# A change to a kernel

A Trainium2 kernel in Tile for eight cores. Each change is traced through the code before it is run; then its result is given, and at the end why.

## The inputs

From the reference program:

~~~python
kernel_name = 'mk_xattn_ffn_d1_seqx_r8_b92c80'
~~~

The reference program's inputs, by name, type and shape, before any split over the cores:

~~~text
x: bfloat16 [64, 64, 256]
ctx_2048: bfloat16 [64, 64, 256]
L0_xattn_Wq: bfloat16 [256, 256]
L0_xattn_Wk: bfloat16 [64, 256]
L0_xattn_Wv: bfloat16 [64, 256]
L0_xattn_Wfc: bfloat16 [256, 256]
L0_xattn_bfc: bfloat16 [256]
L0_ffn_gate_w: bfloat16 [8, 256]
L0_ffn_w1: bfloat16 [8, 256, 352]
L0_ffn_w2: bfloat16 [8, 176, 256]
L0_ffn_sw1: bfloat16 [176, 256]
L0_ffn_sw2: bfloat16 [176, 256]
L0_ffn_sw3: bfloat16 [256, 176]
~~~

## The kernel

This version passes the check below. Lines that stand in the diff are not repeated here, as marked.

~~~python
# ... lines 1 to 7 stand in the diff
BF16 = mybir.dt.bfloat16
U32 = mybir.dt.uint32
# ... lines 10 to 15 stand in the diff
    return {"x": sh, "ctx_2048": sh}
def kernel(tc, ins, outs):
# ... lines 18 to 42 stand in the diff
        ident = cp.tile([128, 128], BF16, name="ident")
        fc = cp.tile([128, 16], F32, name="fc")
        wq = wp.tile([128, 2, 256], BF16, name="wq")
        wkv = wp.tile([128, 256], BF16, name="wkv")
        wfc = wp.tile([128, 2, 256], BF16, name="wfc")
        bfc = cp.tile([128, 256], BF16, name="bfc")
        gw = wp.tile([8, 256], BF16, name="gw")
        swa = wp.tile([128, 2, 256], BF16, name="swa")
        swb = wp.tile([112, 256], BF16, name="swb")
# ... lines 52 to 336 stand in the diff
    n = 0
    for r in range(1, 8):
        s = logical_to_physical_core_id(base + r, arm.node_id_4)
        n += bin(get_dma_mask_from_physical(s, d)).count("1")
    return n
~~~

## The check

Each version is built for the chip and then run in the instruction-level simulator with its race detector on. The run must end, and the outputs must be finite and agree with the reference within bounds. A version can fail by a data race, a semaphore race, a deadlock, NaN or inf, wrong values, a read of memory that it has not written, or a refusal by the build. The simulator fills memory that was never written with NaN and refuses most reads of bytes that still belong to an earlier tile. Tile gives a tile its slot at its first write; tiles of one tag take their slots in the order in which the code first writes them, while other ready work may be reordered; a deadlock over slots is found when the kernel is built.

## Change 1, to the kernel above

~~~diff
--- before.py
+++ after.py
@@ -1,7 +1,7 @@
+import contextlib
 import numpy as np
 import ml_dtypes
 import concourse.bass as bass
-import concourse.tile as tile
 from concourse import mybir
 from concourse.libnrt import logical_to_physical_core_id, PhysicalAddress, get_dma_mask_from_physical
 F32 = mybir.dt.float32
@@ -10,6 +10,7 @@
 ALU = mybir.AluOpType
 ACT = mybir.ActivationFunctionType
 AX = mybir.AxisListType
+ENG = mybir.EngineType
 EPS = 1e-5
 def input_shard_spec():
     sh = (("core_a", "core_b", "hbm"), None, None)
@@ -18,25 +19,23 @@
     nc = tc.nc
     out = outs[0]
     V, S, T, G = nc.vector, nc.scalar, nc.tensor, nc.gpsimd
-    ident_np = np.eye(128, dtype=ml_dtypes.bfloat16)
     p = np.arange(128)
     f32c = np.zeros((128, 16), np.float32)
     for j in range(4):
         f32c[:, j] = ((p % 32) // 8 == j)
     f32c[:, 4:12] = np.arange(8)[None, :]
-    ident_d = nc.inline_tensor(ident_np, "ident_c")
+    ident_d = nc.inline_tensor(np.eye(128, dtype=ml_dtypes.bfloat16), "ident_c")
     f32c_d = nc.inline_tensor(f32c, "f32_c")
-    import contextlib
     with contextlib.ExitStack() as es:
         cp = es.enter_context(tc.tile_pool(name="cp", bufs=1))
         wp = es.enter_context(tc.tile_pool(name="wp", bufs=1))
         ap_ = es.enter_context(tc.tile_pool(name="ap", bufs=1))
         hp_ = es.enter_context(tc.tile_pool(name="hp", bufs=2))
         ps = es.enter_context(tc.tile_pool(name="ps", bufs=1, space=bass.MemoryType.PSUM))
-        def big(name):
-            return ps.tile([128, 2, 512], F32, name=name, tag="big", bufs=3)
-        def mm(name, shape=(128, 512), dt=F32):
-            return ps.tile(list(shape), dt, name=name, tag="mm", bufs=2)
+        def bs(name, shape=(128, 512), dt=F32):
+            return ps.tile(list(shape), dt, name=name, tag="s", bufs=6)
+        def bm(name, shape=(128, 512), dt=F32):
+            return ps.tile(list(shape), dt, name=name, tag="m", bufs=2)
         recv = [ap_.tile([128, 8, 256], BF16, name=f"recv{c}") for c in range(4)]
         xs = ap_.tile([128, 4, 256], BF16, name="xs")
         cs = ap_.tile([128, 4, 256], BF16, name="cs")
@@ -52,285 +51,477 @@
         sw3 = wp.tile([128, 2, 176], BF16, name="sw3")
         w1 = wp.tile([128, 8, 2, 352], BF16, name="w1")
         w2 = wp.tile([128, 11, 256], BF16, name="w2")
+        w1p = wp.tile([128, 2, 2, 11, 8, 16], BF16, name="w1p")
         xv = ins["x"].rearrange("(c b) s d -> (b s) c d", b=2)
         cv = ins["ctx_2048"].rearrange("(c b) s d -> (b s) c d", b=2)
-        nc.sync.dma_start(out=xs[:], in_=xv)
-        nc.scalar.dma_start(out=cs[:], in_=cv)
-        nc.sync.dma_start(out=wq[:], in_=ins["L0_xattn_Wq"].rearrange("(t p) i -> p t i", p=128))
+        es.enter_context(tc.manual_schedule(engines={ENG.PE, ENG.Activation, ENG.DVE, ENG.Pool, ENG.SP}))
+        nc.sync.dma_start(out=xs[:, 0, :], in_=xv[:, 0, :])
         nc.scalar.dma_start(out=ident[:], in_=ident_d[:, :])
+        nc.scalar.dma_start(out=cs[:, 0, :], in_=cv[:, 0, :])
         nc.sync.dma_start(out=wkv[0:64, :], in_=ins["L0_xattn_Wk"][:, :])
         nc.sync.dma_start(out=wkv[64:128, :], in_=ins["L0_xattn_Wv"][:, :])
+        nc.scalar.dma_start(out=wq[:], in_=ins["L0_xattn_Wq"].rearrange("(t p) i -> p t i", p=128))
+        nc.sync.dma_start(out=xs[:, 1, :], in_=xv[:, 1, :])
+        nc.scalar.dma_start(out=cs[:, 1, :], in_=cv[:, 1, :])
+        nc.sync.dma_start(out=xs[:, 2:4, :], in_=xv[:, 2:4, :])
+        nc.sync.dma_start(out=cs[:, 2:4, :], in_=cv[:, 2:4, :])
+        nc.sync.dma_start(out=wfc[:], in_=ins["L0_xattn_Wfc"].rearrange("(t p) i -> p t i", p=128))
+        S.preload_act_table(ACT.Exp)
         nc.gpsimd.dma_start(out=fc[:], in_=f32c_d[:, :])
-        nc.sync.dma_start(out=wfc[:], in_=ins["L0_xattn_Wfc"].rearrange("(t p) i -> p t i", p=128))
+        nc.gpsimd.dma_start(out=gw[:], in_=ins["L0_ffn_gate_w"][:, :])
         nc.gpsimd.dma_start(out=bfc[:], in_=ins["L0_xattn_bfc"][:].unsqueeze(0).broadcast_to([128, 256]))
-        nc.gpsimd.dma_start(out=gw[:], in_=ins["L0_ffn_gate_w"][:, :])
+        for e in range(0, 8, 2):
+            nc.sync.dma_start(out=w1[:, e:e + 2].rearrange("p e k n -> p (e k) n"),
+                              in_=ins["L0_ffn_w1"][e:e + 2].rearrange("e (k p) n -> p (e k) n", p=128))
+        nc.sync.dma_start(out=w2[:].rearrange("p t h -> p (t h)"),
+                          in_=ins["L0_ffn_w2"].rearrange("e (i t) h -> (e i) (t h)", t=11))
         nc.sync.dma_start(out=swa[:, 0, :], in_=ins["L0_ffn_sw1"][0:128, :])
         nc.sync.dma_start(out=swa[:, 1, :], in_=ins["L0_ffn_sw2"][0:128, :])
+        nc.sync.dma_start(out=sw3[:], in_=ins["L0_ffn_sw3"].rearrange("(t p) i -> p t i", p=128))
+        nhalf = cp.tile([128, 4], F32, name="nhalf")
+        avg = cp.tile([128, 128], BF16, name="avg")
+        nones = cp.tile([128, 128], BF16, name="nones")
+        G.memset(nhalf[:], -0.5)
+        vbd = ap_.tile([128, 8, 8, 2, 9], BF16, name="vbd")
+        G.memset(vbd[:], 0.0)
+        for jp in range(2):
+            G.memset(vbd[64 * jp:64 * jp + 64, :, :, jp, 8:9], 1.0)
+        G.memset(avg[:], 1.0 / 128)
+        G.memset(nones[:], -1.0)
         G.memset(swb[:], 0.0)
         nc.gpsimd.dma_start(out=swb[0:48, :], in_=ins["L0_ffn_sw1"][128:176, :])
         nc.gpsimd.dma_start(out=swb[64:112, :], in_=ins["L0_ffn_sw2"][128:176, :])
-        nc.sync.dma_start(out=sw3[:], in_=ins["L0_ffn_sw3"].rearrange("(t p) i -> p t i", p=128))
-        for e in range(8):
-            nc.sync.dma_start(out=w1[:, e], in_=ins["L0_ffn_w1"][e].rearrange("(t p) n -> p t n", p=128))
-            nc.sync.dma_start(
-                out=w2[16 * e:16 * e + 16],
-                in_=ins["L0_ffn_w2"][e].rearrange("(t i) h -> i t h", i=16))
-        w1p = wp.tile([128, 2, 2, 11, 8, 16], BF16, name="w1p")
-        for e in range(8):
-            for k in range(2):
-                G.tensor_copy(w1p[:, k, :, :, e, :], w1[:, e, k, :].rearrange("p (w t i) -> p w t i", w=2, t=11))
-        nhalf = cp.tile([128, 4], F32, name="nhalf")
-        ec = cp.tile([128, 4, 8], F32, name="ec")
-        G.memset(nhalf[:], -0.5)
-        G.memset(ec[:], float(np.e))
-        vbd = ap_.tile([128, 4, 8, 18], BF16, name="vbd")
-        G.memset(vbd[:], 0.0)
-        G.memset(vbd[0:64, :, :, 8:9], 1.0)
-        G.memset(vbd[64:128, :, :, 17:18], 1.0)
-        S.preload_act_table(ACT.Exp)
         with tc.collective(
             replica_groups=[list(range(8))], shared_outs=[r[:] for r in recv], sems=4
         ) as cc:
-            def layernorm(c, src, dst):
-                st = hp_.tile([128, 6], F32, name="st")
-                mv = hp_.tile([128, 2], F32, name="mv")
-                ve = hp_.tile([128, 1], F32, name="ve")
-                rs = hp_.tile([128, 1], F32, name="rs")
-                V.bn_stats(out=st[:], in_=src)
-                V.bn_aggr(out=mv[:], in_=st[:])
-                G.tensor_scalar_add(ve[:], mv[:, 1:2], EPS)
-                G.tensor_tensor(out=rs[:], in0=ve[:], in1=nhalf[:, 0:1], op=ALU.pow)
-                V.tensor_scalar(out=dst, in0=src, scalar1=mv[:, 0:1], scalar2=rs[:],
+            mv1 = ap_.tile([128, 4, 2], F32, name="mv1")
+            mv2 = ap_.tile([128, 4, 2], F32, name="mv2")
+            rs1 = ap_.tile([128, 4], F32, name="rs1")
+            rs2 = ap_.tile([128, 4], F32, name="rs2")
+            def stats(c0, c1, src, mv, rs):
+                for c in range(c0, c1):
+                    st = hp_.tile([128, 6], F32, name="st")
+                    V.bn_stats(out=st[:], in_=src[:, c, :])
+                    V.bn_aggr(out=mv[:, c, :], in_=st[:])
+                ve = hp_.tile([128, c1 - c0], F32, name="ve")
+                V.tensor_scalar_add(ve[:], mv[:, c0:c1, 1], EPS)
+                G.tensor_tensor(out=rs[:, c0:c1], in0=ve[:], in1=nhalf[:, 0:c1 - c0], op=ALU.pow)
+            def norm(c, src, dst, mv, rs):
+                V.tensor_scalar(out=dst[:, c, :], in0=src[:, c, :], scalar1=mv[:, c, 0:1], scalar2=rs[:, c:c + 1],
                                 op0=ALU.subtract, op1=ALU.mult)
-            def tr4(dst_aps, pieces, name, eng):
-                pt = mm(name, (128, 1024), BF16)
-                for (off, in_ap, k, m) in pieces:
-                    T.transpose(pt[0:m, off:off + k], in_ap, ident[0:k, 0:k])
-                for (dst, srcf) in dst_aps:
-                    if eng == "s":
-                        S.copy(dst, srcf(pt))
-                    else:
-                        V.tensor_copy(dst, srcf(pt))
             ctxT = ap_.tile([128, 2, 512], BF16, name="ctxT")
-            tr4([(ctxT[:], lambda pt: pt[:, 0:1024].rearrange("p (k t) -> p k t", k=2))],
-                [(k * 512 + c * 128, cs[:, c, k * 128:(k + 1) * 128], 128, 128)
-                 for c in range(4) for k in range(2)], "pctx", "s")
-            wqT = wp.tile([128, 2, 256], BF16, name="wqT")
-            tr4([(wqT[:], lambda pt: pt[:, 0:512].rearrange("p (k o) -> p k o", k=2))],
-                [(k * 256 + o * 128, wq[:, o, k * 128:(k + 1) * 128], 128, 128)
-                 for o in range(2) for k in range(2)], "pwq", "v")
+            kT = ap_.tile([128, 2, 512], BF16, name="kT")
+            km = ap_.tile([128, 2, 8, 4, 64], BF16, name="km")
+            xn = ap_.tile([128, 4, 256], BF16, name="xn")
+            xnT = ap_.tile([128, 2, 512], BF16, name="xnT")
+            xT = ap_.tile([128, 2, 512], BF16, name="xT")
+            qT = ap_.tile([128, 2, 512], BF16, name="qT")
             wkT = wp.tile([128, 2, 8, 4, 8], BF16, name="wkT")
             wvT = wp.tile([128, 2, 64], BF16, name="wvT")
-            pkv = mm("pkv", (128, 2, 128), BF16)
-            for k in range(2):
-                T.transpose(pkv[:, k, :], wkv[:, k * 128:(k + 1) * 128], ident[:])
-            for k in range(2):
-                V.tensor_copy(wkT[:, k], pkv[:, k, 0:64].rearrange("p (g d) -> p g d", g=8)
-                              .unsqueeze(2).broadcast_to([128, 8, 4, 8]))
-            V.tensor_copy(wvT[:], pkv[:, :, 64:128])
-            xn = ap_.tile([128, 4, 256], BF16, name="xn")
-            xnT = ap_.tile([128, 2, 512], BF16, name="xnT")
-            for c in range(4):
-                layernorm(c, xs[:, c, :], xn[:, c, :])
-            for h in range(2):
-                pt = mm(f"pxn", (128, 2, 256), BF16)
-                for c2 in range(2):
-                    c = 2 * h + c2
+            wqT = wp.tile([128, 2, 256], BF16, name="wqT")
+            def transp(pt, src, c0, c1):
+                for c in range(c0, c1):
                     for k in range(2):
-                        T.transpose(pt[:, k, c2 * 128:(c2 + 1) * 128], xn[:, c, k * 128:(k + 1) * 128], ident[:])
-                V.tensor_copy(xnT[:, :, h * 256:(h + 1) * 256], pt[:])
-            kT = ap_.tile([128, 2, 512], BF16, name="kT")
-            for t in range(2):
-                pk = mm("pk")
-                for k in range(2):
-                    T.matmul(pk[:], lhsT=wkT[:, k, 4 * t:4 * t + 4].rearrange("p a b c -> p (a b c)"),
-                             rhs=ctxT[:, k, :], start=(k == 0), stop=(k == 1))
-                S.copy(kT[:, t, :], pk[:])
-            pv = mm("pv", (128, 4, 64))
-            for c in range(4):
-                for k in range(2):
-                    T.matmul(pv[:, c, :], lhsT=ctxT[:, k, c * 128:(c + 1) * 128], rhs=wvT[:, k, :],
-                             start=(k == 0), stop=(k == 1))
-            for b in range(2):
-                V.tensor_copy(vbd[64 * b:64 * b + 64, :, :, 9 * b:9 * b + 8],
-                              pv[64 * b:64 * b + 64].rearrange("p c (g d) -> p c g d", g=8))
-            qT = ap_.tile([128, 2, 512], BF16, name="qT")
-            qm = ap_.tile([128, 2, 4, 512], BF16, name="qm")
-            for h in range(2):
-                pq = mm("pq", (128, 2, 256))
+                        T.transpose(pt[:, k, (c - c0) * 128:(c - c0 + 1) * 128],
+                                    src[:, c, k * 128:(k + 1) * 128], ident[:])
+            def ctx_t(c0, c1):
+                n = (c1 - c0) * 128
+                pt = bs("pctx", (128, 2, n), BF16)
+                transp(pt, cs, c0, c1)
+                S.copy(ctxT[:, :, c0 * 128:c1 * 128], pt[:])
+            def kproj(c0, c1):
+                n = (c1 - c0) * 128
+                sl = slice(c0 * 128, c1 * 128)
+                pk = bs("pk", (128, 2, n))
                 for t in range(2):
                     for k in range(2):
-                        T.matmul(pq[:, t, :], lhsT=wqT[:, k, t * 128:(t + 1) * 128],
-                                 rhs=xnT[:, k, h * 256:(h + 1) * 256], start=(k == 0), stop=(k == 1))
-                S.copy(qT[:, :, h * 256:(h + 1) * 256], pq[:])
-                for j in range(4):
-                    for t in range(2):
-                        eng = V if t == 0 else G
-                        eng.tensor_scalar_mul(qm[:, t, j, h * 256:(h + 1) * 256],
-                                              qT[:, t, h * 256:(h + 1) * 256], fc[:, j:j + 1])
-            xb = ap_.tile([128, 4, 256], F32, name="xb")
-            G.tensor_tensor(out=xb[:], in0=xs[:], in1=bfc[:].unsqueeze(1).broadcast_to([128, 4, 256]), op=ALU.add)
-            wfcT = wp.tile([128, 2, 256], BF16, name="wfcT")
-            wfp = wp.tile([128, 2, 2, 128], BF16, name="wfp")
-            for o in range(2):
-                G.tensor_copy(wfp[:, o].rearrange("p h (a d) -> p h a d", d=8),
-                              wfc[:, o].rearrange("p (a h d) -> p h a d", h=2, d=8))
-            tr4([(wfcT[:], lambda pt: pt[:, 0:512].rearrange("p (k o) -> p k o", k=2))],
-                [(h * 256 + o * 128, wfp[:, o, h, :], 128, 128)
-                 for o in range(2) for h in range(2)], "pwfc", "v")
+                        T.matmul(pk[:, t, :], lhsT=wkT[:, k, 4 * t:4 * t + 4].rearrange("p a b c -> p (a b c)"),
+                                 rhs=ctxT[:, k, sl], start=(k == 0), stop=(k == 1))
+                S.copy(kT[:, :, sl], pk[:])
+                nb = 2 * (c1 - c0)
+                for t in range(2):
+                    for j in range(4):
+                        V.tensor_scalar_mul(km[:, t, 2 * c0:2 * c1, j, :],
+                                            kT[:, t, sl].rearrange("p (b q) -> p b q", b=nb), fc[:, j:j + 1])
+            def vproj(c0, c1):
+                nb = 2 * (c1 - c0)
+                pv = bs("pv", (128, nb, 64))
+                for b in range(nb):
+                    tok = c0 * 128 + b * 64
+                    for jp in range(2):
+                        for k in range(2):
+                            T.matmul(pv[64 * jp:64 * jp + 64, b, :], lhsT=ctxT[:, k, tok:tok + 64],
+                                     rhs=wvT[:, k, :], start=(k == 0), stop=(k == 1))
+                for jp in range(2):
+                    V.tensor_copy(vbd[64 * jp:64 * jp + 64, 2 * c0:2 * c1, :, jp, 0:8],
+                                  pv[64 * jp:64 * jp + 64].rearrange("p b (g d) -> p b g d", g=8))
+            def xn_t(c0, c1):
+                n = (c1 - c0) * 128
+                pt = bs("pxn", (128, 2, n), BF16)
+                transp(pt, xn, c0, c1)
+                V.tensor_copy(xnT[:, :, c0 * 128:c1 * 128], pt[:])
+            def qproj(c0, c1):
+                n = (c1 - c0) * 128
+                sl = slice(c0 * 128, c1 * 128)
+                pq = bs("pq", (128, 2, n))
+                for t in range(2):
+                    for k in range(2):
+                        T.matmul(pq[:, t, :], lhsT=wqT[:, k, t * 128:(t + 1) * 128], rhs=xnT[:, k, sl],
+                                 start=(k == 0), stop=(k == 1))
+                S.copy(qT[:, :, sl], pq[:])
+            def x_t(c0, c1, eng):
+                n = (c1 - c0) * 128
+                pt = bm("pxT", (128, 2, n), BF16)
+                transp(pt, xs, c0, c1)
+                eng(xT[:, :, c0 * 128:c1 * 128], pt[:])
             isq = 1.0 / float(np.sqrt(8.0))
+            PT = ap_.tile([128, 4, 4, 2, 2, 2, 64], BF16, name="PT")
+            rec = ap_.tile([128, 4, 32], F32, name="rec")
             x2 = ap_.tile([128, 4, 256], F32, name="x2")
             x2n = ap_.tile([128, 4, 256], BF16, name="x2n")
             x2nT = ap_.tile([128, 2, 512], BF16, name="x2nT")
-            for c in range(4):
-                PT = hp_.tile([128, 4, 2, 4, 64], BF16, name="PT")
-                for half in range(2):
-                    sc = big("sc")
-                    scv = sc[:].rearrange("p r (t j q) -> p r t j q", t=2, j=4)
-                    for t in range(2):
-                        for rr in range(2):
-                            r = 2 * half + rr
-                            for b in range(2):
+            tl = ap_.tile([128, 4, 8], F32, name="tl")
+            wfcT = wp.tile([128, 2, 256], BF16, name="wfcT")
+            gT = wp.tile([128, 2, 8], BF16, name="gT")
+            bfcT = wp.tile([128, 2, 128], BF16, name="bfcT")
+            gwh = wp.tile([128, 2, 8], BF16, name="gwh")
+            gwl = wp.tile([128, 2, 8], BF16, name="gwl")
+            sgn = wp.tile([128, 8], F32, name="sgn")
+            sc = {}
+            def scores(units):
+                for u in units:
+                    sc[u] = bs("sc", (128, 2, 2, 2, 64))
+                for t in range(2):
+                    for jh in range(2):
+                        for b in range(2):
+                            for u in units:
+                                c, r = divmod(u, 4)
                                 tok = c * 128 + b * 64
-                                T.matmul(scv[64 * b:64 * b + 64, rr, t],
-                                         lhsT=kT[32 * r:32 * r + 32, t, tok:tok + 64],
-                                         rhs=qm[32 * r:32 * r + 32, t, :, tok:tok + 64],
-                                         start=True, stop=True)
-                    S.activation(PT[:, 2 * half:2 * half + 2].rearrange("p r t j q -> p r (t j q)"), sc[:], ACT.Exp, scale=isq)
-                po = mm("po", (128, 8, 2, 2, 9))
+                                T.matmul(sc[u][:, t, jh, b, :],
+                                         lhsT=km[32 * r:32 * r + 32, t, 2 * c + b, 2 * jh:2 * jh + 2, :].rearrange("p j q -> p (j q)"),
+                                         rhs=qT[32 * r:32 * r + 32, t, tok:tok + 64], start=True, stop=True)
+            def exps(units):
+                for u in units:
+                    c, r = divmod(u, 4)
+                    S.activation(PT[:, c, r].rearrange("p t jh b q -> p (t jh b q)"),
+                                 sc[u][:].rearrange("p t jh b q -> p (t jh b q)"), ACT.Exp, scale=isq)
+            st_ = {}
+            def pvs(c):
+                po = bm("po", (128, 8, 2, 2, 9))
                 for g in range(8):
                     for jh in range(2):
-                        T.matmul(po[:, g, jh],
-                                 lhsT=PT[:, g % 4, g // 4, 2 * jh:2 * jh + 2, :].rearrange("p j q -> p (j q)"),
-                                 rhs=vbd[:, c, g, :], start=True, stop=True)
-                rec = hp_.tile([128, 16, 2], F32, name="rec")
-                pov = po[:].rearrange("p g jh b e -> p (g jh) b e")
-                V.reciprocal(rec[:], pov[:, :, :, 8])
-                ao = hp_.tile([128, 2, 16, 8], BF16, name="ao")
-                V.tensor_tensor(out=ao[:].rearrange("p b a d -> p a b d"), in0=pov[:, :, :, 0:8],
-                                in1=rec[:].unsqueeze(3).broadcast_to([128, 16, 2, 8]), op=ALU.mult)
-                pa = mm("pa", (128, 2, 128), BF16)
-                for b in range(2):
-                    T.transpose(pa[:, b, :], ao[:, b].rearrange("p a d -> p (a d)"), ident[:])
-                aT = hp_.tile([128, 2, 2, 64], BF16, name="aT")
-                V.tensor_copy(aT[:].rearrange("p h b q -> p b h q"),
-                              pa[:].rearrange("p b (h q) -> p b h q", h=2))
-                px = mm("px", (128, 256))
-                for h in range(2):
-                    T.matmul(px[:], lhsT=aT[:, h].rearrange("p b q -> p (b q)"), rhs=wfcT[:, h, :],
-                             start=(h == 0), stop=(h == 1))
-                V.tensor_tensor(out=x2[:, c, :], in0=px[:], in1=xb[:, c, :], op=ALU.add)
-                layernorm(c, x2[:, c, :], x2n[:, c, :])
-                p2 = mm("p2", (128, 2, 128), BF16)
-                for k in range(2):
-                    T.transpose(p2[:, k, :], x2n[:, c, k * 128:(k + 1) * 128], ident[:])
-                V.tensor_copy(x2nT[:, :, c * 128:(c + 1) * 128], p2[:])
-            gT = wp.tile([128, 2, 8], BF16, name="gT")
+                        for b in range(2):
+                            T.matmul(po[64 * b:64 * b + 64, g, jh], lhsT=PT[:, c, g % 4, g // 4, jh, b, :],
+                                     rhs=vbd[:, 2 * c + b, g], start=True, stop=True)
+                pov = po[:].rearrange("p g jh jp e -> p (g jh jp) e")
+                V.reciprocal(rec[:, c, :], pov[:, :, 8])
+                ao = hp_.tile([128, 32, 8], BF16, name="ao")
+                V.tensor_tensor(out=ao[:], in0=pov[:, :, 0:8],
+                                in1=rec[:, c, :].unsqueeze(2).broadcast_to([128, 32, 8]), op=ALU.mult)
+                st_[c] = ao
+            def tail1(c, eng):
+                ao = st_[c]
+                pa = bm("pa", (128, 2, 128), BF16)
+                for k in range(2):
+                    T.transpose(pa[:, k, :], ao[:, 16 * k:16 * k + 16].rearrange("p a d -> p (a d)"), ident[:])
+                aT = hp_.tile([128, 2, 128], BF16, name="aT")
+                eng(aT[:], pa[:])
+                px = bm("px", (128, 264))
+                T.matmul(px[:, 0:256], lhsT=avg[:], rhs=bfc[:], start=True, stop=False)
+                for k in range(2):
+                    T.matmul(px[:, 0:256], lhsT=aT[:, k, :], rhs=wfcT[:, k, :], start=False, stop=(k == 1))
+                sl = slice(c * 128, (c + 1) * 128)
+                for k in range(2):
+                    T.matmul(px[:, 256:264], lhsT=xT[:, k, sl], rhs=gT[:, k, :], start=(k == 0), stop=False)
+                for k in range(2):
+                    T.matmul(px[:, 256:264], lhsT=bfcT[:, k, :], rhs=gT[:, k, :], start=False, stop=False)
+                for k in range(2):
+                    T.matmul(px[:, 256:264], lhsT=aT[:, k, :], rhs=gwl[:, k, :], start=False, stop=False)
+                for k in range(2):
+                    T.matmul(px[:, 256:264], lhsT=aT[:, k, :], rhs=gwh[:, k, :], start=False, stop=(k == 1))
+                V.tensor_tensor(out=x2[:, c, :], in0=px[:, 0:256], in1=xs[:, c, :], op=ALU.add)
+                stats(c, c + 1, x2, mv2, rs2)
+                V.scalar_tensor_tensor(out=tl[:, c, :], in0=sgn[:], scalar=mv2[:, c, 0:1], in1=px[:, 256:264],
+                                       op0=ALU.mult, op1=ALU.add)
+                norm(c, x2, x2n, mv2, rs2)
+            def tail2(c, eng):
+                p2 = bm("p2", (128, 2, 128), BF16)
+                transp(p2, x2n, c, c + 1)
+                eng(x2nT[:, :, c * 128:(c + 1) * 128], p2[:])
+            mx = ap_.tile([128, 4, 8], F32, name="mx")
+            ix = ap_.tile([128, 4, 8], U32, name="ix")
+            dd = ap_.tile([128, 4, 8], F32, name="dd")
+            th = ap_.tile([128, 4, 8], F32, name="th")
+            ee = ap_.tile([128, 4, 8], F32, name="ee")
+            zz = ap_.tile([128, 4], F32, name="zz")
+            tt = ap_.tile([128, 4], F32, name="tt")
+            ixf = ap_.tile([128, 4, 2], F32, name="ixf")
+            oh = ap_.tile([128, 2, 4, 8], F32, name="oh")
+            cw = ap_.tile([128, 4, 8], F32, name="cw")
+            cwx = ap_.tile([128, 4, 8, 16], BF16, name="cwx")
+            cwb = ap_.tile([128, 512], BF16, name="cwb")
+            def router1(c0, c1):
+                n = c1 - c0
+                cl = slice(c0, c1)
+                for c in range(c0, c1):
+                    V.max(mx[:, c, :], tl[:, c, :])
+                    V.max_index(ix[:, c, :], mx[:, c, :], tl[:, c, :])
+                V.tensor_tensor(out=dd[:, cl], in0=mx[:, cl], in1=mx[:, cl, 0:1].broadcast_to([128, n, 8]),
+                                op=ALU.subtract)
+                V.tensor_tensor(out=dd[:, cl], in0=dd[:, cl], in1=rs2[:, cl].unsqueeze(2).broadcast_to([128, n, 8]),
+                                op=ALU.mult)
+                S.activation(th[:, cl], dd[:, cl], ACT.Tanh, scale=0.5)
+                V.tensor_copy(ixf[:, cl], ix[:, cl, 0:2])
+                for k in range(2):
+                    V.tensor_tensor(out=oh[:, k, cl], in0=ixf[:, cl, k:k + 1].broadcast_to([128, n, 8]),
+                                    in1=fc[:, 4:12].unsqueeze(1).broadcast_to([128, n, 8]), op=ALU.is_equal)
+            def router2(c0, c1):
+                n = c1 - c0
+                cl = slice(c0, c1)
+                V.tensor_scalar(out=ee[:, cl], in0=th[:, cl], scalar1=-1.0, scalar2=1.0, op0=ALU.mult, op1=ALU.add)
+                V.reciprocal(ee[:, cl], ee[:, cl])
+                V.scalar_tensor_tensor(out=ee[:, cl], in0=th[:, cl], scalar=1.0, in1=ee[:, cl],
+                                       op0=ALU.add, op1=ALU.mult)
+                V.tensor_reduce(zz[:, cl], ee[:, cl], axis=AX.X, op=ALU.add)
+                V.tensor_tensor(out=tt[:, cl], in0=ee[:, cl, 0], in1=ee[:, cl, 1], op=ALU.add)
+                V.scalar_tensor_tensor(out=tt[:, cl], in0=zz[:, cl], scalar=1e-20, in1=tt[:, cl],
+                                       op0=ALU.mult, op1=ALU.add)
+                V.reciprocal(tt[:, cl], tt[:, cl])
+                for k in range(2):
+                    V.tensor_tensor(out=oh[:, k, cl], in0=oh[:, k, cl], in1=ee[:, cl, k:k + 1].broadcast_to([128, n, 8]),
+                                    op=ALU.mult)
+                V.tensor_tensor(out=cw[:, cl], in0=oh[:, 0, cl], in1=oh[:, 1, cl], op=ALU.add)
+                for c in range(c0, c1):
+                    V.tensor_scalar_mul(cwx[:, c], cw[:, c].unsqueeze(2).broadcast_to([128, 8, 16]), tt[:, c:c + 1])
+                pcw = bm("pcw", (128, n * 128), BF16)
+                for c in range(c0, c1):
+                    T.transpose(pcw[:, (c - c0) * 128:(c - c0 + 1) * 128], cwx[:, c].rearrange("p e i -> p (e i)"), ident[:])
+                S.copy(cwb[:, c0 * 128:c1 * 128], pcw[:])
+            hT = ap_.tile([128, 13, 512], BF16, name="hT")
             swaT = wp.tile([128, 2, 2, 128], BF16, name="swaT")
             swbT = wp.tile([128, 2, 112], BF16, name="swbT")
             sw3aT = wp.tile([128, 256], BF16, name="sw3aT")
-            sw3bT = wp.tile([48, 256], BF16, name="sw3bT")
-            tr4([(gT[:], lambda pt: pt[:, 0:16].rearrange("p (k o) -> p k o", k=2)),
-                 (swbT[:], lambda pt: pt[:, 128:128 + 224].rearrange("p (k o) -> p k o", k=2))],
-                [(k * 8, gw[:, k * 128:(k + 1) * 128], 8, 128) for k in range(2)]
-                + [(128 + k * 112, swb[:, k * 128:(k + 1) * 128], 112, 128) for k in range(2)], "pw1", "v")
-            tr4([(swaT[:], lambda pt: pt[:, 0:512].rearrange("p (w k o) -> p w k o", w=2, k=2))],
-                [(w * 256 + k * 128, swa[:, w, k * 128:(k + 1) * 128], 128, 128)
-                 for w in range(2) for k in range(2)], "pw2", "v")
-            tr4([(sw3aT[:], lambda pt: pt[:, 0:256]), (sw3bT[:], lambda pt: pt[0:48, 256:512])],
-                [(t * 128, sw3[:, t, 0:128], 128, 128) for t in range(2)]
-                + [(256 + t * 128, sw3[:, t, 128:176], 128, 48) for t in range(2)], "pw3", "v")
-            pl = mm("pl", (128, 4, 8))
-            for c in range(4):
-                for k in range(2):
-                    T.matmul(pl[:, c, :], lhsT=x2nT[:, k, c * 128:(c + 1) * 128], rhs=gT[:, k, :],
-                             start=(k == 0), stop=(k == 1))
-            lg = ap_.tile([128, 4, 8], F32, name="lg")
-            mx = ap_.tile([128, 4, 8], F32, name="mx")
-            ix = ap_.tile([128, 4, 8], U32, name="ix")
-            dd = ap_.tile([128, 4, 8], F32, name="dd")
-            ee = ap_.tile([128, 4, 8], F32, name="ee")
-            zz = ap_.tile([128, 4], F32, name="zz")
-            tt = ap_.tile([128, 4], F32, name="tt")
-            rr_ = ap_.tile([128, 4], F32, name="rr_")
-            ixf = ap_.tile([128, 4, 2], F32, name="ixf")
-            wt = ap_.tile([128, 4, 2], F32, name="wt")
-            oh = ap_.tile([128, 2, 4, 8], F32, name="oh")
-            V.tensor_copy(lg[:], pl[:])
-            for c in range(4):
-                V.max(mx[:, c, :], lg[:, c, :])
-            for c in range(4):
-                V.max_index(ix[:, c, :], mx[:, c, :], lg[:, c, :])
-            V.tensor_tensor(out=dd[:], in0=mx[:], in1=mx[:, :, 0:1].broadcast_to([128, 4, 8]), op=ALU.subtract)
-            G.tensor_tensor(out=ee[:], in0=ec[:], in1=dd[:], op=ALU.pow)
-            V.tensor_copy(ixf[:], ix[:, :, 0:2])
-            for k in range(2):
-                V.tensor_tensor(out=oh[:, k], in0=ixf[:, :, k:k + 1].broadcast_to([128, 4, 8]),
-                                in1=fc[:, 4:12].unsqueeze(1).broadcast_to([128, 4, 8]), op=ALU.is_equal)
-            V.tensor_reduce(zz[:], ee[:], axis=AX.X, op=ALU.add)
-            V.tensor_tensor(out=tt[:], in0=ee[:, :, 0], in1=ee[:, :, 1], op=ALU.add)
-            V.scalar_tensor_tensor(out=tt[:], in0=zz[:], scalar=1e-20, in1=tt[:], op0=ALU.mult, op1=ALU.add)
-            V.reciprocal(rr_[:], tt[:])
-            V.tensor_tensor(out=wt[:], in0=ee[:, :, 0:2], in1=rr_[:].unsqueeze(2).broadcast_to([128, 4, 2]), op=ALU.mult)
-            for k in range(2):
-                V.tensor_tensor(out=oh[:, k], in0=oh[:, k], in1=wt[:, :, k:k + 1].broadcast_to([128, 4, 8]), op=ALU.mult)
-            cw = ap_.tile([128, 4, 8], F32, name="cw")
-            V.tensor_tensor(out=cw[:], in0=oh[:, 0], in1=oh[:, 1], op=ALU.add)
-            cwx = ap_.tile([128, 4, 8, 16], BF16, name="cwx")
-            V.tensor_copy(cwx[:], cw[:].unsqueeze(3).broadcast_to([128, 4, 8, 16]))
-            pcw = mm("pcw", (128, 512), BF16)
-            for c in range(4):
-                T.transpose(pcw[:, c * 128:(c + 1) * 128], cwx[:, c].rearrange("p e i -> p (e i)"), ident[:])
-            cwb = ap_.tile([128, 512], BF16, name="cwb")
-            V.tensor_copy(cwb[:], pcw[:])
-            hT = ap_.tile([128, 13, 512], BF16, name="hT")
-            gu = big("gu")
-            for w in range(2):
-                for k in range(2):
-                    T.matmul(gu[:, w, :], lhsT=swaT[:, w, k, :], rhs=x2nT[:, k, :], start=(k == 0), stop=(k == 1))
-            sg = hp_.tile([128, 512], BF16, name="sg", bufs=3)
-            S.activation(sg[:], gu[:, 0, :], ACT.Silu)
-            V.tensor_tensor(out=hT[:, 11, :], in0=sg[:], in1=gu[:, 1, :], op=ALU.mult)
-            gu = big("gu")
-            for k in range(2):
-                T.matmul(gu[0:112, 0, :], lhsT=swbT[:, k, :], rhs=x2nT[:, k, :], start=(k == 0), stop=(k == 1))
-            sg = hp_.tile([128, 512], BF16, name="sg", bufs=3)
-            S.activation(sg[0:48, :], gu[0:48, 0, :], ACT.Silu)
-            V.tensor_tensor(out=hT[0:48, 12, :], in0=sg[0:48, :], in1=gu[64:112, 0, :], op=ALU.mult)
-            for t in range(11):
-                gu = big("gu")
+            sw3bT = wp.tile([128, 256], BF16, name="sw3bT")
+            def up_mm(dst, t, w, sl):
+                for k in range(2):
+                    if t < 11:
+                        l = w1p[:, k, w, t].rearrange("p e i -> p (e i)")
+                    else:
+                        l = swaT[:, w, k, :]
+                    T.matmul(dst, lhsT=l, rhs=x2nT[:, k, sl], start=(k == 0), stop=(k == 1))
+            def up(ts, c0, c1, pool_mul):
+                n = (c1 - c0) * 128
+                nt = len(ts)
+                sl = slice(c0 * 128, c1 * 128)
+                gu = bs("gu", (128, 2, nt, n))
+                if ts == [12]:
+                    for k in range(2):
+                        T.matmul(gu[0:112, 0, 0, :], lhsT=swbT[:, k, :], rhs=x2nT[:, k, sl], start=(k == 0), stop=(k == 1))
+                    sg = hp_.tile([128, nt, n], BF16, name="sg", bufs=4)
+                    S.activation(sg[0:48], gu[0:48, 0], ACT.Silu)
+                    V.tensor_tensor(out=hT[0:48, 12, sl], in0=sg[0:48, 0], in1=gu[64:112, 0, 0], op=ALU.mult)
+                    return
                 for w in range(2):
-                    for k in range(2):
-                        T.matmul(gu[:, w, :], lhsT=w1p[:, k, w, t].rearrange("p e i -> p (e i)"),
-                                 rhs=x2nT[:, k, :], start=(k == 0), stop=(k == 1))
-                sg = hp_.tile([128, 512], BF16, name="sg", bufs=3)
-                S.activation(sg[:], gu[:, 0, :], ACT.Silu)
-                hu = hp_.tile([128, 512], BF16, name="hu", bufs=3)
-                V.tensor_tensor(out=hu[:], in0=sg[:], in1=gu[:, 1, :], op=ALU.mult)
-                G.tensor_tensor(out=hT[:, t, :], in0=hu[:], in1=cwb[:], op=ALU.mult)
+                    for i, t in enumerate(ts):
+                        up_mm(gu[:, w, i, :], t, w, sl)
+                sg = hp_.tile([128, nt, n], BF16, name="sg", bufs=4)
+                S.activation(sg[:], gu[:, 0], ACT.Silu)
+                if ts[0] >= 11:
+                    V.tensor_tensor(out=hT[:, ts[0], sl].unsqueeze(1), in0=sg[:], in1=gu[:, 1], op=ALU.mult)
+                    return
+                hu = hp_.tile([128, nt, n], BF16, name="hu", bufs=4)
+                V.tensor_tensor(out=hu[:], in0=sg[:], in1=gu[:, 1], op=ALU.mult)
+                eng = G if pool_mul else V
+                eng.tensor_tensor(out=hT[:, ts[0]:ts[0] + nt, sl], in0=hu[:],
+                                  in1=cwb[:, sl].unsqueeze(1).broadcast_to([128, nt, n]), op=ALU.mult)
+            def down(py, ci, c, t, first, last):
+                sl = slice(c * 128, (c + 1) * 128)
+                r = w2[:, t, :] if t < 11 else (sw3aT[:] if t == 11 else sw3bT[:])
+                T.matmul(py[:, ci, :], lhsT=hT[:, t, sl], rhs=r, start=first, stop=last)
             ov = out.rearrange("(r c b) s d -> c (b s) r d", r=8, c=4)
-            for c in range(4):
-                py = mm("py", (128, 256))
-                sl = slice(c * 128, (c + 1) * 128)
-                T.matmul(py[:], lhsT=hT[:, 11, sl], rhs=sw3aT[:], start=True, stop=False)
-                T.matmul(py[:], lhsT=hT[0:48, 12, sl], rhs=sw3bT[:], start=False, stop=False)
-                for t in range(11):
-                    T.matmul(py[:], lhsT=hT[:, t, sl], rhs=w2[:, t, :], start=False, stop=(t == 10))
-                yo = hp_.tile([128, 256], BF16, name="yo", bufs=4)
-                V.tensor_tensor(out=yo[:], in0=py[:], in1=x2[:, c, :], op=ALU.add)
-                for arm in tc.SwitchCoreId([mybir.EngineType.Pool, mybir.EngineType.SP], n=256):
+            def send(py, ci, c):
+                V.tensor_tensor(out=recv[c][:, 0, :], in0=py[:, ci, :], in1=x2[:, c, :], op=ALU.add)
+                for arm in tc.SwitchCoreId([ENG.Pool, ENG.SP], n=256):
                     rank = arm.logical % 8
                     if rank == 0:
-                        nc.gpsimd.tensor_copy(recv[c][:, 0, :], yo[:])
-                        cc.wait_entry_barrier(synchronizes=[recv[c][:]])
+                        if c == 0:
+                            cc.wait_entry_barrier(synchronizes=[r[:] for r in recv])
                         cc.wait_inc(cc.sems[c], inc_total(arm), acquire=[recv[c][:]])
                         nc.sync.dma_start(out=ov[c], in_=recv[c][:])
                     else:
                         dst = PhysicalAddress.from_phys(
                             logical_to_physical_core_id(arm.logical - rank, arm.node_id_4), node_id=arm.node_id_4)
-                        cc.remote_dma(recv[c][:, rank, :], yo[:], remote_sem=cc.sems[c],
+                        cc.remote_dma(recv[c][:, rank, :], recv[c][:, 0, :], remote_sem=cc.sems[c],
                                       pid=dst.pnc, routing_id=dst.rid,
                                       dma_engine_mask=get_dma_mask_from_physical(arm.pa.phys, dst.phys))
+            def w1_perm(e, k):
+                G.tensor_copy(w1p[:, k, :, :, e, :],
+                              w1[:, e, k, :].rearrange("p (w i t) -> p w t i", w=2, t=11))
+            G.memset(hT[:, 12, :], 0.0)
+            G.memset(sw3bT[:], 0.0)
+            pkv = bm("pkv", (128, 2, 128), BF16)
+            stats(0, 1, xs, mv1, rs1)
+            ctx_t(0, 1)
+            for k in range(2):
+                T.transpose(pkv[:, k, :], wkv[:, k * 128:(k + 1) * 128], ident[:])
+            for k in range(2):
+                V.tensor_copy(wkT[:, k], pkv[:, k, 0:64].rearrange("p (g d) -> p g d", g=8)
+                              .unsqueeze(2).broadcast_to([128, 8, 4, 8]))
+            norm(0, xs, xn, mv1, rs1)
+            pwq = bm("pwq", (128, 2, 256), BF16)
+            for o in range(2):
+                for k in range(2):
+                    T.transpose(pwq[:, k, o * 128:(o + 1) * 128], wq[:, o, k * 128:(k + 1) * 128], ident[:])
+            S.copy(wqT[:], pwq[:])
+            xn_t(0, 1)
+            kproj(0, 1)
+            qproj(0, 1)
+            V.tensor_copy(wvT[:], pkv[:, :, 64:128])
+            scores([0, 1, 2, 3])
+            stats(1, 2, xs, mv1, rs1)
+            ctx_t(1, 2)
+            norm(1, xs, xn, mv1, rs1)
+            xn_t(1, 2)
+            kproj(1, 2)
+            qproj(1, 2)
+            exps([0, 1])
+            vproj(0, 1)
+            scores([4, 5])
+            exps([2, 3])
+            stats(2, 4, xs, mv1, rs1)
+            ctx_t(2, 4)
+            norm(2, xs, xn, mv1, rs1)
+            norm(3, xs, xn, mv1, rs1)
+            w1_perm(0, 0)
+            w1_perm(0, 1)
+            pwf = bm("pwf", (128, 2, 256), BF16)
+            for o in range(2):
+                for k in range(2):
+                    T.transpose(pwf[:, k, o * 128:(o + 1) * 128], wfc[:, o, k * 128:(k + 1) * 128], ident[:])
+            V.tensor_copy(wfcT[:], pwf[:])
+            x_t(0, 2, V.tensor_copy)
+            pg = bm("pg", (128, 2, 8 + 128), BF16)
+            for k in range(2):
+                T.transpose(pg[:, k, 0:8], gw[:, k * 128:(k + 1) * 128], ident[0:8, 0:8])
+            for k in range(2):
+                T.transpose(pg[:, k, 8:136], bfc[:, k * 128:(k + 1) * 128], ident[:])
+            V.tensor_copy(gT[:], pg[:, :, 0:8])
+            V.tensor_copy(bfcT[:], pg[:, :, 8:136])
+            pgw = bm("pgw", (128, 3, 8))
+            for k in range(2):
+                for o in range(2):
+                    T.matmul(pgw[:, k, :], lhsT=wfc[:, o, k * 128:(k + 1) * 128], rhs=gT[:, o, :],
+                             start=(o == 0), stop=(o == 1))
+            for k in range(2):
+                T.matmul(pgw[:, 2, :], lhsT=nones[:], rhs=gT[:, k, :], start=(k == 0), stop=(k == 1))
+            V.tensor_copy(gwh[:], pgw[:, 0:2, :])
+            V.tensor_tensor(out=gwl[:], in0=pgw[:, 0:2, :], in1=gwh[:], op=ALU.subtract)
+            V.tensor_copy(sgn[:], pgw[:, 2, :])
+            xn_t(2, 4)
+            exps([4])
+            kproj(2, 4)
+            qproj(2, 4)
+            exps([5])
+            pvs(0)
+            vproj(1, 2)
+            scores([6, 7, 8, 9])
+            exps([6, 7])
+            tail1(0, V.tensor_copy)
+            pvs(1)
+            for e in (0, 1):
+                for k in range(2):
+                    if e:
+                        w1_perm(e, k)
+            vproj(2, 4)
+            exps([8, 9])
+            scores([10, 11, 12, 13])
+            tail1(1, V.tensor_copy)
+            for e in (2, 3):
+                for k in range(2):
+                    w1_perm(e, k)
+            tail2(0, S.copy)
+            exps([10, 11])
+            pvs(2)
+            router1(0, 2)
+            scores([14, 15])
+            tail2(1, S.copy)
+            exps([12, 13, 14, 15])
+            S.preload_act_table(ACT.Silu)
+            router2(0, 2)
+            for e in (4, 5, 6, 7):
+                for k in range(2):
+                    w1_perm(e, k)
+            A = (0, 2)
+            up([0], *A, True)
+            up([1], *A, True)
+            pvs(3)
+            up([2], *A, True)
+            tail1(2, S.copy)
+            up([3], *A, True)
+            up([4], *A, True)
+            tail2(2, S.copy)
+            up([5], *A, True)
+            tail1(3, S.copy)
+            pw1 = bm("pw1", (128, 512), BF16)
+            for w in range(2):
+                for k in range(2):
+                    T.transpose(pw1[:, w * 256 + k * 128:w * 256 + k * 128 + 128], swa[:, w, k * 128:(k + 1) * 128], ident[:])
+            S.copy(swaT[:].rearrange("p w k o -> p (w k o)"), pw1[:])
+            up([6], *A, True)
+            tail2(3, S.copy)
+            pw2 = bm("pw2", (128, 2, 112), BF16)
+            for k in range(2):
+                T.transpose(pw2[:, k, :], swb[:, k * 128:(k + 1) * 128], ident[0:112, 0:112])
+            S.copy(swbT[:], pw2[:])
+            up([7], *A, True)
+            router1(2, 4)
+            pw3 = bm("pw3", (128, 2, 256), BF16)
+            for t in range(2):
+                T.transpose(pw3[:, 0, t * 128:(t + 1) * 128], sw3[:, t, 0:128], ident[:])
+                T.transpose(pw3[0:48, 1, t * 128:(t + 1) * 128], sw3[:, t, 128:176], ident[:])
+            S.copy(sw3aT[:], pw3[:, 0, :])
+            S.copy(sw3bT[0:48], pw3[0:48, 1, :])
+            up([8], *A, True)
+            router2(2, 4)
+            up([9], *A, False)
+            up([10], *A, False)
+            up([11], *A, False)
+            up([12], *A, False)
+            pyA = bm("pyA", (128, 2, 256))
+            order = list(range(13))
+            B = (2, 3)
+            C = (3, 4)
+            pairs = [[0, 1], [2, 3], [4, 5], [6, 7], [8, 9], [10], [11], [12]]
+            dn = [(ci, t) for ci in range(2) for t in order]
+            di = 0
+            for i, pr in enumerate(pairs):
+                up(pr, *B, i in (0, 2))
+                for _ in range(4):
+                    if di < len(dn):
+                        ci, t = dn[di]
+                        down(pyA, ci, ci, t, t == 0, t == 12)
+                        if t == 12:
+                            send(pyA, ci, ci)
+                        di += 1
+            while di < len(dn):
+                ci, t = dn[di]
+                down(pyA, ci, ci, t, t == 0, t == 12)
+                if t == 12:
+                    send(pyA, ci, ci)
+                di += 1
+            pyB = bm("pyB", (128, 1, 256))
+            dn = order[:]
+            for i, pr in enumerate(pairs):
+                up(pr, *C, i in (0, 2))
+                for _ in range(2):
+                    if dn:
+                        t = dn.pop(0)
+                        down(pyB, 0, 2, t, t == 0, t == 12)
+            send(pyB, 0, 2)
+            pyC = bm("pyC", (128, 1, 256))
+            for t in order:
+                down(pyC, 0, 3, t, t == 0, t == 12)
+            send(pyC, 0, 3)
 def inc_total(arm):
     base = arm.logical - arm.logical % 8
     d = logical_to_physical_core_id(base, arm.node_id_4)
~~~

### Trace

1. Hunks in order.
   - Imports: `contextlib` moves up, `ENG` is added.
   - Pools: PSUM tags `big`/`mm` become `s` (6) and `m` (2).
   - Loads: split per chunk. `w1`/`w2` get an (i t) layout, and `manual_schedule` covers five engines.
   - Constants: `avg`, `nones`, and a larger `vbd` [128,8,8,2,9].
   - Layernorm becomes `stats`/`norm`.
   - Attention: the mask moves from q to k (`km`), with one PSUM tile per (chunk, row group).
   - Router: logits come from `xT`, `bfcT`, `gwh`, `gwl`, `sgn`, and softmax goes through Tanh.
   - FFN: half A, then chunks 2 and 3.
   - Send: `yo` is replaced by `recv[c][:, 0, :]`, with one entry barrier.
   - A hand-ordered main sequence ends the hunk.

2. PSUM space. `sc` is 2·2·2·64·4 = 2048 B. `gu` is 2·1·256·4 = 2048 B in half A and 2·2·128·4 = 2048 B for pairs in B and C. `pyA` is 2·256·4 = 2048 B, `px` 1056 B. So each tile takes one bank, and 6 + 2 = 8 banks, which is exactly what a partition has.

3. Can the `s` slots lock up? After `scores([0, 1, 2, 3])` four are held and two are free. `ctx_t(1, 2)`, `xn_t`, `kproj`, `qproj` each take one and release it by the copy that ends the helper. Then `exps([0, 1])` frees two, `vproj(0, 1)` uses one, and `scores([4, 5])` leaves sc2–sc5 held until `exps([2, 3])`. In the middle, `scores([6, 7, 8, 9])` holds four, and `exps([6, 7])` comes before `vproj(2, 4)`. Late, sc12–sc15 are held and `exps([12, 13, 14, 15])` precedes the first `up`. With slots drawn from a free pool, no request exceeds six.

4. The `m` slots. `pkv` stays until `V.tensor_copy(wvT[:], pkv[:, :, 64:128])`, `pwq` until `S.copy(wqT[:], pwq[:])`, and both precede `pwf`. In `tail1`, `pa` is released by the `aT` copy and `px` by the `tl` instruction. At the end `pyA` is drained by two sends before `pyC` needs a slot. No cycle appears.

5. Row tiles. Do two row groups write one bank? In `scores`, `r = u % 4`, and `sc[u]` receives only `km[32 * r:32 * r + 32, ...]`. Each tile therefore sees one row group. The Trainium skill's PSUM page names writes from different row tiles into one bank as a collision, and the per-unit tile avoids that.

6. Accumulation groups. `px[:, 0:256]` gets its start from `avg`, then two matmuls, and stops. Only then does `px[:, 256:264]` start with `start=(k == 0)`. The same PSUM page says a first matmul clears bits over the bank and not data, and the first group adds nothing afterwards. In `pyA`, `dn` runs all 13 t for ci=0 before ci=1. Both orders are safe.

7. Attention layout. `kT` partition 32r+8j+d belongs to kv group 4t+r. `fc[:, j:j+1]` selects head j, so score rows are (jp, key) and columns are queries. `pvs` reads `PT[:, c, g % 4, g // 4, jh, b, :]`, that is r=g%4 and t=g//4, against `vbd[:, 2 * c + b, g]`. Head order g·4+2jh+jp is natural, and `wfcT` is now transposed unpermuted to match.

8. Expert layout. `w2` row (i t) is i·11+t, and `w1_perm` reads `(w i t)` into w, t, i, so hidden units agree. Calls cover e=0, then 1, then 2–3, then 4–7, each for k=0,1. All are traced before the first `up`.

9. Padding. `hT[:, 12, :]` and `sw3bT` are read over 128 partitions although only 0:48 gets data. `G.memset(hT[:, 12, :], 0.0)` and `G.memset(sw3bT[:], 0.0)` write the rest first.

10. Router algebra. (1+tanh(d/2))/(1−tanh(d/2)) = e^d, and `dd` is scaled by `rs2` first. `tl` = px + mean·(−Σg), which is the unscaled logit. `bfc` enters through `avg`: 128 equal rows times 1/128. The formula holds if every operand is filled.

11. Operands of `tail1`, by writer. `gT`, `bfcT`, `gwh`, `gwl`, `sgn`, `wfcT` are written over their whole extent in the block around `pg` and `pgw`, before `tail1(0, V.tensor_copy)`. `aT` and `mv2` are written in the call.

12. `xT` is [128, 2, 512]. Its only writer is `eng(xT[:, :, c0 * 128:c1 * 128], pt[:])` inside `x_t`. Who calls `x_t`? The main sequence has `x_t(0, 2, V.tensor_copy)`, which fills columns 0:256. The similarly named `xn_t(2, 4)` writes `xnT`, not `xT`. From `pwf` through `pvs(3)` and on to the sends there is no second `x_t` call.

13. The reads. `tail1(0)` takes columns 0:128 and `tail1(1)` 128:256, both written. `tail1(2, S.copy)` executes `T.matmul(px[:, 256:264], lhsT=xT[:, k, sl], rhs=gT[:, k, :], ...)` with `sl` = 256:384, and `tail1(3, S.copy)` takes 384:512. Could another write fill them? `xT` belongs to `ap_` with one buffer under its own name, no memset names it, and no DMA targets it. Those bytes are unwritten on every schedule.

14. Consequence. Unwritten SBUF holds NaN, so `px[:, 256:264]` for chunk 2 is NaN, then `tl`, `mx`, `dd`, `ee`, `cw`, and finally the output of chunks 2 and 3. The `x2` columns 0:256 are separate and stay finite, but the gates spoil the result.

15. Send, briefly. Each core writes `recv[c][:, 0, :]`, and nonzero ranks write rank 0's `recv[c][:, rank, :]`, which are disjoint. The one barrier at c=0 names all four buffers, and each `wait_inc` still acquires its own `recv[c]`. Internals of the collective are not printed; no fault shows in these lines.

16. Weighing. The only fault found is the missing transpose of x for chunks 2 and 3, certain and independent of timing. It is met at the first router matmul of `tail1(2)`. The originating event is a read of never-written `xT` columns 256:384, and NaN is what that read delivers. The forecast is a failure by an unwritten read, with a NaN report as the nearest alternative naming.

Verdict before the run: it reads memory that it has not written, or goes out of bounds (chance of passing: 3 in 100).

### Result

The version read memory that it had not written, or went out of bounds.

~~~text
concourse.bass_interp.WorkerFailure: Worker process crashed during simulation: 1 (exit code 1), 2 (exit code 1), 3 (exit code 1), 4 (exit code 1), 5 (exit code 1), 6 (exit code 1), 7 (exit code 1), 8 (exit code 1)
Worker 1 raised RuntimeError: Attempt to read data for sbuf tensor xT_178 (id: 38) accessed memory that's uninitialized
(The other workers' errors are in this exception's `raised`, and on stderr.)
~~~

## Trying a fix

Steps 12 and 13 of the trace found this fault. The message's `xT_178` is the tile `xT`, whose columns 256:512 no `x_t` call fills before `tail1(2, S.copy)` and `tail1(3, S.copy)` read them. A repair has to supply the missing call for chunks 2 and 3.

~~~diff
--- before.py
+++ after.py
@@ -401,4 +401,5 @@
             V.tensor_copy(wfcT[:], pwf[:])
             x_t(0, 2, V.tensor_copy)
+            x_t(2, 4, V.tensor_copy)
             pg = bm("pg", (128, 2, 8 + 128), BF16)
             for k in range(2):
~~~

The two calls together write all 512 columns of `xT` before any `tail1`. The added PSUM tile is 2·256·2 = 1024 B under tag `m`, so it takes one of the two slots and is released by its own Vector copy before `pg` and `pgw` need both; no cycle arises. The load of `xs[:, 2:4, :]` is already awaited by the Vector work on chunks 2 and 3. What remains is a second fault, in the router or the send, that the crash hid. Chance of passing: 88 in 100.

The patched version passed the check.

The run confirms that the added call was all the check lacked; the patched version was not run on a chip. The patch cures the fault: `xT` columns 256:512 now hold real transposed x before `tail1` reads them. It gives up no part of the change. A single `x_t(0, 4, V.tensor_copy)` would also do by the code: its PSUM tile of 2·512·2 = 2048 B fits one bank.

## Why change 1 failed

The deciding rule is that a matmul must not read memory never written; it comes from the check. Before the change there was no `xT`: the router took its logits from `x2nT`, which the loop over c filled for all four chunks.

The code shows a chip would be harmed too (not run): leftover SBUF bytes would enter the gate logits of chunks 2 and 3.

The trace in hindsight. The forecast was right. Steps 12 and 13 decided it.

Step 1 says "`w1`/`w2` get an (i t) layout" among the loads. Only the `w2` load does; `w1` loads as `e (k p) n`, and its split `(w i t)` is in `w1_perm`, as step 8 has it. The loads of `xs` and `cs` are not split fully per chunk either: chunks 2 and 3 share one load each, `xs[:, 2:4, :]` and `cs[:, 2:4, :]`.

Step 3 says that each helper releases its slot by the copy that ends it. In `kproj` the copy `S.copy(kT[:, :, sl], pk[:])` is the last use of the PSUM tile, but the `km` multiplications, which read `kT`, end the helper. The slot count is unchanged.

Step 10, on the router, says that `bfc` enters through `avg`. That line feeds `px[:, 0:256]`, so `x2` and its mean; the logits in `px[:, 256:264]` take `bfc` from `bfcT`. The fault does not turn on this.

Step 16 says "NaN is what that read delivers". The simulator refused the read and stopped there, so the NaN chain of step 14 was not run.

The result settles the doubt between an unwritten read and a NaN report. Step 15 left the collective's internals open; the failing run says nothing about them, while the patched version passed the check with the send lines unchanged.

To carry over. When a change adds a transposed copy that is filled by chunk ranges, list every call that fills it and compare the union of written columns with every later read, chunk by chunk. Similarly named helpers, here `x_t` and `xn_t`, must be counted separately.
